# A change to a kernel

A Trainium2 kernel in Tile for eight cores. Each change is traced through the code before it is run; then its result is given, and at the end why.

## The inputs

From the reference program:

~~~python
kernel_name = 'mk_seq_preln_d1_jaxref_r8_f6f91c'
~~~

The reference program's inputs, by name, type and shape, before any split over the cores:

~~~text
L0_attn_x: bfloat16 [16, 256, 128]
L0_attn_Wd_q_w: bfloat16 [128, 64]
L0_attn_Wd_q_b: bfloat16 [64]
L0_attn_Wu_q_w: bfloat16 [64, 128]
L0_attn_Wu_q_b: bfloat16 [128]
L0_attn_Wq_r_w: bfloat16 [64, 128]
L0_attn_Wq_r_b: bfloat16 [128]
L0_attn_Wk_r_w: bfloat16 [128, 128]
L0_attn_Wk_r_b: bfloat16 [128]
L0_attn_Wd_kv_w: bfloat16 [128, 64]
L0_attn_Wd_kv_b: bfloat16 [64]
L0_attn_Wu_k_w: bfloat16 [64, 128]
L0_attn_Wu_k_b: bfloat16 [128]
L0_attn_Wu_v_w: bfloat16 [64, 128]
L0_attn_Wu_v_b: bfloat16 [128]
L0_attn_Wo_w: bfloat16 [128, 128]
L0_attn_Wo_b: bfloat16 [128]
L0_ffn_gate_w: bfloat16 [128, 24]
L0_ffn_gate_b: bfloat16 [24]
L0_ffn_w1: bfloat16 [24, 128, 512]
L0_ffn_b1: bfloat16 [24, 512]
L0_ffn_w2: bfloat16 [24, 512, 128]
L0_ffn_b2: bfloat16 [24, 128]
~~~

## The kernel

This version passes the check below.

~~~python
import numpy as np
import concourse.bass as bass
import concourse.tile as tile
from concourse import mybir
BF = mybir.dt.bfloat16
F32 = mybir.dt.float32
U32 = mybir.dt.uint32
I32 = mybir.dt.int32
F16 = mybir.dt.float16
ACT = mybir.ActivationFunctionType
ALU = mybir.AluOpType
AX = mybir.AxisListType
NE = 24
def input_shard_spec():
    return {"L0_attn_x": (("core_a", "core_b", "hbm"), None, None)}
def _tables():
    import ml_dtypes
    bf = ml_dtypes.bfloat16
    p = np.arange(128)
    ident = np.eye(128, dtype=np.float32)
    bones = (p[:, None] // 8 == p[None, :] // 8).astype(np.float32)
    sel = np.zeros((128, 128), np.float32)
    sel[p % 32 == 0, :] = 1.0
    mask = np.stack([((p // 8) % 4 == j) for j in range(4)], 1).astype(np.float32)
    pos = np.arange(256, dtype=np.float32)[:, None]
    ids = np.arange(64, dtype=np.float32)
    theta = (np.float32(10000.0) ** (-2.0 * ids) / 64).astype(np.float32)
    r = (pos * theta[None]).astype(np.float32)
    order = np.concatenate([np.arange(0, 256, 2), np.arange(1, 256, 2)])
    cos, sin = np.cos(r).T[:, order], np.sin(r).T[:, order]
    cs = np.zeros((128, 2, 256), np.float32)
    cs[0::2, 0] = cos
    cs[1::2, 0] = cos
    cs[0::2, 1] = -sin
    cs[1::2, 1] = sin
    iota = np.tile(np.arange(NE, dtype=np.float32)[None], (128, 1))
    half = np.stack([(p < 64), (p >= 64)], 1).astype(np.float32)
    f32c = np.concatenate([mask, iota, half], 1).astype(np.float32)
    lt = (p[:, None] < p[None, :]).astype(np.float32)
    ones = np.ones((128, 128), np.float32)
    le = np.where(p[:, None] < NE, np.tile(p[:, None].astype(np.float32), (1, 128)), 0.0)
    i64 = np.tile(np.arange(1, 65, dtype=np.float32)[None], (128, 1))
    i256 = np.tile(np.arange(1, 257, dtype=np.float32)[None], (128, 1))
    i8 = np.tile(np.arange(8, dtype=np.float32)[None], (128, 1))
    rr = np.zeros((128, 4, 12, 4), np.float32)
    rr[:, :, :, 0] = p[:, None, None]
    rr[:, :, :, 1] = 128.0 * np.arange(4)[None, :, None]
    bfa = ident.astype(bf)
    bfc = np.concatenate([bones, lt, ones, le, i64, i256, i8, rr.reshape(128, 192), sel], 1).astype(bf)
    i512 = np.tile(np.arange(512)[None], (128, 1)).astype(np.float16)
    return bfa, bfc, f32c, cs.astype(np.float16), i512
SAFE2 = (80.0 * 12.0) ** 2
NV = 8
def moe(nc, tc, cp, wp, d):
    I, lt, ones, le, i64, i256, i8c, half = (d[k] for k in ("I", "lt", "ones", "le", "i64", "i256", "i8c", "half"))
    Rt, cw, M12, Mk, gk, xn2, ident, i512, b1p, b2p, w1, w2, x1, mine = (d[k] for k in (
        "Rt", "cw", "M12", "Mk", "gk", "xn2", "ident", "i512", "b1p", "b2p", "w1", "w2", "x1", "mine"))
    V, T, S = nc.vector, nc.tensor, nc.scalar
    with tc.tile_pool(name="psX", bufs=2, space=bass.MemoryType.PSUM) as psX, \
            tc.tile_pool(name="psH", bufs=2, space=bass.MemoryType.PSUM) as psH, \
            tc.tile_pool(name="psY", bufs=1, space=bass.MemoryType.PSUM) as psY:
        prk = psX.tile([128, 4, NE], F32, tag="px", name="prk")
        for t in range(4):
            T.matmul(prk[:, t, :], lt, M12[:, t, 0:NE], start=True, stop=(t == 0))
            for u in range(t):
                T.matmul(prk[:, t, :], ones, M12[:, u, 0:NE], start=False, stop=(u == t - 1))
        pcn = psY.tile([128, 64], F32, tag="pi", name="pcn")
        for t in range(4):
            T.matmul(pcn[:, 0:1], M12[:, t, :], ones[:, 0:1], start=(t == 0), stop=(t == 3))
        rk1 = cp.tile([128, 4, NE], BF, name="rk1")
        V.scalar_tensor_tensor(rk1[:], prk[:], 1.0, M12[:, :, 0:NE], ALU.add, ALU.mult)
        nb = cp.tile([128, 2], F32, name="nb")
        V.tensor_scalar(nb[:, 0:1], pcn[:, 0:1], 1.0 / 32.0, -33.0 / 32.0 - 0.5 + 1.0 / 64.0, ALU.mult, ALU.add)
        V.tensor_scalar(nb[:, 0:1], nb[:, 0:1], 8388608.0, -8388608.0, ALU.add, ALU.add)
        V.tensor_scalar(nb[:, 0:1], nb[:, 0:1], 0.0, None, ALU.max)
        nbm = cp.tile([128, 1 + NE], BF, name="nbm")
        V.tensor_copy(nbm[:, 0:1], nb[:, 0:1])
        V.tensor_scalar(nbm[:, 1:], lt[:, 0:NE], nb[:, 0:1], None, ALU.mult)
        pst = psY.tile([128, 64], F32, tag="pi", name="pst")
        T.matmul(pst[:, 0:1], lt, nbm[:, 0:1], start=True, stop=True)
        T.matmul(pst[:, 1:1 + NE], ones, nbm[:, 1:], start=True, stop=True)
        T.matmul(pst[:, 32:33], ones, nbm[:, 0:1], start=True, stop=True)
        se = cp.tile([128, 2], F32, name="se")
        V.tensor_copy(se[:, 0:1], pst[:, 0:1])
        V.tensor_tensor(se[:, 1:2], pst[:, 0:1], nb[:, 0:1], ALU.add)
        ntot = cp.tile([128, 1], I32, name="ntot")
        V.tensor_scalar(ntot[:], pst[:, 32:33], float(-NV), 0.0, ALU.add, ALU.max)
        st63 = cp.tile([128, NE], F32, name="st63")
        V.tensor_scalar(st63[:], pst[:, 1:1 + NE], 32.0, -63.0, ALU.mult, ALU.add)
        Eb = cp.tile([128, NV], BF, name="Eb")
        Eb2 = cp.tile([128, NV], BF, name="Eb2")
        V.tensor_scalar(Eb2[:], i8c, se[:, 1:2], None, ALU.is_lt)
        V.scalar_tensor_tensor(Eb[:], i8c, se[:, 0:1], Eb2[:], ALU.is_ge, ALU.mult)
        pei = psY.tile([128, 64], F32, tag="pi", name="pei")
        T.matmul(pei[:, 0:NV], le, Eb[:], start=True, stop=True)
        eid = cp.tile([1, NV], I32, name="eid")
        V.tensor_copy(eid[:], pei[0:1, 0:NV])
        w1o = cp.tile([128, NV, 512], BF, name="w1o")
        w2o = cp.tile([128, NV, 4, 128], BF, name="w2o")
        for q in range(NV // 4):
            _, vals = nc.values_load_multi_w_load_instructions(eid[0:1, 4 * q:4 * q + 4], engines=[mybir.EngineType.SP], min_val=0, max_val=NE - 1,
                                                               skip_runtime_bounds_check_because="one-hot times iota of 24 is in 0..23")
            for k in range(4):
                nc.sync.dma_start(out=w1o[:, 4 * q + k, :], in_=I["w1"][bass.ds(vals[k], 1)].rearrange("o d f -> d (o f)"))
                nc.sync.dma_start(out=w2o[:, 4 * q + k], in_=I["w2"][bass.ds(vals[k], 1)].rearrange("o (p c) d -> p (o c) d", c=4))
        acc = psY.tile([128, 4, 128], F32, tag="acc", name="acc")
        tcw = psX.tile([128, 4, 128], BF, tag="px", name="tcw")
        for t in range(4):
            T.transpose(tcw[:, t, :], cw[:, t, :], ident)
        cwT = cp.tile([128, 4, 128], BF, name="cwT")
        V.tensor_copy(cwT[:], tcw[:])
        for t in range(4):
            T.matmul(acc[:, t, :], cwT[:, t, :], b2p[:], start=(t == 0), stop=True, skip_group_check=True)
        v1 = cp.tile([128, 4, NE], F32, name="v1")
        V.tensor_tensor(v1[:], prk[:], st63[:, None, :].to_broadcast([128, 4, NE]), ALU.add)
        V.scalar_tensor_tensor(v1[:], prk[:], 64.0, v1[:], ALU.is_ge, ALU.mult)
        pk = cp.tile([128, 8], F32, name="pk")
        v2 = cp.tile([128, 2, 4, NE], F32, name="v2")
        V.tensor_tensor(v2[:], Mk[:], v1[:, None].to_broadcast([128, 2, 4, NE]), ALU.mult)
        V.tensor_reduce(pk[:], v2[:].rearrange("p k t e -> p (k t) e"), AX.X, ALU.add)
        def ffn(nblk, bw, Ehot, w1f, w2f, xg, tokid, gate, base):
            per = nblk // 2
            hTs = []
            for G in range(2):
                ph = psH.tile([128, per, 4, bw], F32, tag="ph", name="ph")
                for c in range(4):
                    T.matmul(ph[:, :, c, :], b1p[:].rearrange("p (f c) -> p c f", c=4)[:, c, :], Ehot[:, G * per:(G + 1) * per, None].to_broadcast([128, per, bw]),
                             start=(c == 0), stop=True, skip_group_check=True)
                for i in range(per):
                    for c in range(4):
                        T.matmul(ph[:, i, c, :], w1f(G * per + i, c), xg[:, G * 128 + i * bw:G * 128 + (i + 1) * bw],
                                 start=False, stop=True, skip_group_check=True)
                hT = wp.tile([128, per, 4, bw], BF, tag="hT", name="hT", bufs=4)
                S.activation(hT[:], ph[:], ACT.Gelu)
                hTs.append(hT)
            py = psY.tile([128, 2, 128], F32, tag="py", name="py")
            for G in range(2):
                for i in range(per):
                    for c in range(4):
                        T.matmul(py[i * bw:(i + 1) * bw, G, :], hTs[G][:, i, c, :], w2f(G * per + i, c), start=(c == 0), stop=(c == 3),
                                 tile_position=(0, i * bw))
            yb = wp.tile([128, 2, 128], BF, tag="yb", name="yb")
            S.copy(yb[:], py[:])
            for G in range(2):
                C = wp.tile([128, 512], BF, tag="C", name="C", bufs=4)
                V.tensor_scalar(C[:], i512[:], tokid[:, G:G + 1], gate[:, G:G + 1], ALU.is_equal, ALU.mult)
                for t in range(4):
                    T.matmul(acc[:, t, :], C[:, t * 128:(t + 1) * 128], yb[:, G, :], start=False, stop=True, skip_group_check=True)
        w1v = w1[:].rearrange("p e (f c) -> p e c f", c=4)
        w1ov = w1o[:].rearrange("p e (f c) -> p e c f", c=4)
        for ch in range(6):
            Pm = wp.tile([128, 4, 4, 64], BF, tag="Pm", name="Pm", bufs=3)
            for t in range(4):
                V.tensor_tensor(Pm[:, t], i64[:, None, :].to_broadcast([128, 4, 64]), rk1[:, t, 4 * ch:4 * ch + 4, None].to_broadcast([128, 4, 64]), ALU.is_equal)
            px = psX.tile([128, 256], F32, tag="px", name="px")
            pi = psY.tile([128, 64], F32, tag="pi", name="pi")
            Pf = Pm[:].rearrange("p t e r -> p t (e r)")
            for t in range(4):
                T.matmul(px[:], xn2[:, t, :], Pf[:, t, :], start=(t == 0), stop=(t == 3))
            for G in range(2):
                for t in range(4):
                    T.matmul(pi[:, 4 * G:4 * G + 4], Pf[:, t, G * 128:(G + 1) * 128], Rt[:, t, 2 * ch + G, :], start=(t == 0), stop=(t == 3))
            xg = wp.tile([128, 256], BF, tag="xg", name="xg")
            V.tensor_copy(xg[:], px[:])
            inf = wp.tile([128, 2, 4], F32, tag="inf", name="inf")
            V.tensor_copy(inf[:], pi[:, 0:8].rearrange("p (g c) -> p g c", g=2))
            tg = wp.tile([128, 2, 2], F32, tag="tg", name="tg")
            V.tensor_tensor(tg[:, 0, :], inf[:, :, 0], inf[:, :, 1], ALU.add)
            V.tensor_scalar(tg[:, 1, :], inf[:, :, 2], half[:, 0:1], None, ALU.mult)
            V.scalar_tensor_tensor(tg[:, 1, :], inf[:, :, 3], half[:, 1:2], tg[:, 1, :], ALU.mult, ALU.add)
            ffn(4, 64, ident[:, 4 * ch:4 * ch + 4], lambda i, c: w1v[:, 4 * ch + i, c, :], lambda i, c: w2[:, 4 * ch + i, c, :], xg, tg[:, 0], tg[:, 1], 256 * ch)
        Po = wp.tile([128, 8, 256], BF, tag="Po", name="Po")
        for q in range(8):
            V.tensor_scalar(Po[:, q, :], i256, pk[:, q:q + 1], None, ALU.is_equal)
        Ro = cp.tile([128, 8, 4], BF, name="Ro")
        nc.gpsimd.tensor_copy(Ro[:, :, 0:2], Rt[:, :, 0, 0:2][:, None].to_broadcast([128, 2, 4, 2]))
        nc.gpsimd.tensor_copy(Ro[:, :, 2], gk[:].rearrange("p k t -> p (k t)"))
        px = psX.tile([128, 256], F32, tag="px", name="px")
        pi = psY.tile([128, 64], F32, tag="pi", name="pi")
        for q in range(8):
            T.matmul(px[:], xn2[:, q % 4, :], Po[:, q, :], start=(q == 0), stop=(q == 7))
        for G in range(2):
            for q in range(8):
                T.matmul(pi[:, 4 * G:4 * G + 3], Po[:, q, G * 128:(G + 1) * 128], Ro[:, q, 0:3], start=(q == 0), stop=(q == 7))
        xg = wp.tile([128, 256], BF, tag="xg", name="xg")
        V.tensor_copy(xg[:], px[:])
        tg = wp.tile([128, 2, 2], F32, tag="tg", name="tg")
        inf = wp.tile([128, 2, 4], F32, tag="inf", name="inf")
        V.tensor_copy(inf[:, :, 0:3], pi[:, 0:8].rearrange("p (g c) -> p g c", g=2)[:, :, 0:3])
        V.tensor_tensor(tg[:, 0, :], inf[:, :, 0], inf[:, :, 1], ALU.add)
        V.tensor_copy(tg[:, 1, :], inf[:, :, 2])
        ffn(NV, 32, Eb[:], lambda i, c: w1ov[:, i, c, :], lambda i, c: w2o[:, i, c, :], xg, tg[:, 0], tg[:, 1], 1536)
        V.tensor_tensor(mine[:], x1[:], acc[:], ALU.add)
def kernel(tc, ins, outs):
    nc = tc.nc
    I = {k.replace("L0_attn_", "").replace("L0_ffn_", ""): v for k, v in ins.items()}
    bfa_np, bfc_np, f32c_np, cs_np, i512_np = _tables()
    bfa_d = nc.inline_tensor(bfa_np, name="bfa")
    bfc_d = nc.inline_tensor(bfc_np, name="bfc")
    f32c_d = nc.inline_tensor(f32c_np, name="f32c")
    cs_d = nc.inline_tensor(cs_np, name="cs")
    i512_d = nc.inline_tensor(i512_np, name="i512")
    V, T, S, G = nc.vector, nc.tensor, nc.scalar, nc.gpsimd
    from contextlib import ExitStack
    with ExitStack() as st:
        cp = st.enter_context(tc.tile_pool(name="const", bufs=1))
        wp = st.enter_context(tc.tile_pool(name="work", bufs=2))
        def row(v):
            return v.rearrange("(o d) -> o d", o=1)
        WP = cp.tile([128, 3, 128], BF, name="WP")
        WC = cp.tile([128, 3, 128], BF, name="WC")
        wd = cp.tile([128, 128], BF, name="wd")
        BG = cp.tile([128, 128 + NE], BF, name="BG")
        b1p = cp.tile([128, 512], BF, name="b1p")
        b2p = cp.tile([128, 128], BF, name="b2p")
        nh = cp.tile([128, 4], F32, name="nh")
        M12 = cp.tile([128, 4, 128], BF, name="M12")
        cw = cp.tile([128, 4, 128], BF, name="cw")
        vaug = cp.tile([128, 4, 16, 9], BF, name="vaug")
        V.memset(WP[:, 2, :], 0.0)
        V.memset(nh[:, 0:2], -0.5)
        V.memset(nh[:, 2:4], float(np.e))
        V.memset(WP[64:128, 0, :], 0.0)
        V.memset(WC[:], 0.0)
        V.memset(BG[:], 0.0)
        V.memset(vaug[:], 1.0)
        for t_ in (M12, cw, b1p, b2p):
            V.memset(t_[:], 0.0)
        x_sb = cp.tile([128, 2, 2, 128], BF, name="x_sb")
        ident_t = cp.tile([128, 128], BF, name="ident_sb")
        cs = cp.tile([128, 2, 256], F16, name="cs_sb")
        f32c = cp.tile([128, 6 + NE], F32, name="f32c_sb")
        bfc = cp.tile([128, bfc_np.shape[1]], BF, name="bfc_sb")
        wo = cp.tile([128, 128], BF, name="wo")
        gw = cp.tile([128, NE], BF, name="gw")
        i512 = cp.tile([128, 512], F16, name="i512_sb")
        w1 = cp.tile([128, NE, 512], BF, name="w1")
        w2 = cp.tile([128, NE, 4, 128], BF, name="w2")
        SP = nc.sync
        SP.dma_start(out=x_sb[:, 0], in_=I["x"][0].rearrange("(p q) d -> p q d", q=2))
        S.dma_start(out=ident_t[:], in_=bfa_d[:, :])
        SP.dma_start(out=wd[:, 0:64], in_=I["Wd_q_w"][:, :])
        S.dma_start(out=wd[:, 64:128], in_=I["Wd_kv_w"][:, :])
        def brow(r, c0, c1, n):
            G.dma_start(out=WP[r:r + 1, 2, c0:c1], in_=row(I[n]))
        brow(0, 0, 64, "Wd_q_b")
        brow(0, 64, 128, "Wd_kv_b")
        SP.dma_start(out=WP[:, 1, :], in_=I["Wk_r_w"][:, :])
        S.dma_start(out=WP[0:64, 0, :], in_=I["Wq_r_w"][:, :])
        brow(4, 0, 128, "Wk_r_b")
        brow(2, 0, 128, "Wq_r_b")
        SP.dma_start(out=cs[:], in_=cs_d[:, :, :])
        S.dma_start(out=WC[0:64, 0, :], in_=I["Wu_q_w"][:, :])
        brow(3, 0, 128, "Wu_k_b")
        SP.dma_start(out=WC[64:128, 1, :], in_=I["Wu_k_w"][:, :])
        SP.dma_start(out=f32c[:], in_=f32c_d[:, :])
        SP.dma_start(out=x_sb[:, 1], in_=I["x"][1].rearrange("(p q) d -> p q d", q=2))
        SP.dma_start(out=WC[64:128, 2, :], in_=I["Wu_v_w"][:, :])
        SP.dma_start(out=bfc[:], in_=bfc_d[:, :])
        SP.dma_start(out=wo[:], in_=I["Wo_w"][:, :])
        SP.dma_start(out=gw[:], in_=I["gate_w"][:, :])
        SP.dma_start(out=b1p[0:NE, :], in_=I["b1"][:, :])
        SP.dma_start(out=b2p[0:NE, :], in_=I["b2"][:, :])
        SP.dma_start(out=i512[:], in_=i512_d[:, :])
        for q in range(6):
            e0 = q * 4
            SP.dma_start(out=w1[:, e0:e0 + 4, :], in_=I["w1"][e0:e0 + 4].rearrange("e d f -> d e f"))
            SP.dma_start(out=w2[:, e0:e0 + 4], in_=I["w2"][e0:e0 + 4].rearrange("e (p c) d -> p e c d", c=4))
        ident = ident_t[:]
        bones, lt, ones, le, i64, i256, i8c = (bfc[:, x:y] for x, y in ((0, 128), (128, 256), (256, 384), (384, 512), (512, 576), (576, 832), (832, 840)))
        rr = bfc[:, 840:1032].rearrange("p (t g c) -> p t g c", t=4, g=12)
        sel = bfc[:, 1032:1160]
        mask = f32c[:, 0:4]
        iota = f32c[:, 4:4 + NE]
        half = f32c[:, 4 + NE:6 + NE]
        Rt = cp.tile([128, 4, 12, 4], BF, name="Rt")
        Mk = cp.tile([128, 2, 4, NE], BF, name="Mk")
        gk = cp.tile([128, 2, 4], BF, name="gk")
        xn2 = cp.tile([128, 4, 128], BF, name="xn2")
        x1 = cp.tile([128, 4, 128], F32, name="x1")
        wsw = cp.tile([128, 3, 128], BF, name="wsw")
        s2 = WP[:].rearrange("p w (i two) -> p w i two", two=2)
        d2 = wsw[:].rearrange("p w (i two) -> p w i two", two=2)
        QT = cp.tile([128, 2, 256], BF, name="QT")
        KT = cp.tile([128, 2, 256], BF, name="KT")
        QM = cp.tile([128, 2, 4, 256], BF, name="QM")
        xn = cp.tile([128, 2, 2, 128], BF, name="xn")
        xnT = cp.tile([128, 2, 256], BF, name="xnT")
        ctT = cp.tile([128, 2, 256], BF, name="ctT")
        t12 = cp.tile([128, 2, 2, 2, 256], BF, name="t12")
        at = cp.tile([128, 2, 2, 4, 4, 8], BF, name="at")
        bnd = cp.tile([128, 2], F32, name="bnd")
        dummy = cp.tile([128, 1], F32, name="dummy")
        mv = cp.tile([128, 2, 2, 2], F32, name="mv")
        ve = cp.tile([128, 2, 2], F32, name="ve")
        vaug5 = vaug[:].rearrange("p t (g j) c -> p t g j c", j=4)
        D = bass.ds
        def ln_stats(src, w):
            for t in range(2):
                bs = wp.tile([128, 6], F32, tag="bs", name="bs", bufs=4)
                V.bn_stats(bs[:], src(t))
                V.bn_aggr(mv[:, w, t, :], bs[:])
            V.tensor_scalar(ve[:, w, :], mv[:, w, :, 1], 1e-5, None, ALU.add)
        def ln_apply(src, dst, w):
            rs = wp.tile([128, 2], F32, tag="rs", name="rs", bufs=4)
            G.tensor_tensor(rs[:], ve[:, w, :], nh[:, 0:2], ALU.pow)
            for t in range(2):
                V.tensor_scalar(dst(t), src(t), mv[:, w, t, 0:1], rs[:, t:t + 1], ALU.subtract, ALU.mult)
        ENG = mybir.EngineType
        with tc.tile_pool(name="psM", bufs=1, space=bass.MemoryType.PSUM) as psM, \
                tc.tile_pool(name="psO", bufs=1, space=bass.MemoryType.PSUM) as psO, \
                tc.tile_pool(name="psT", bufs=3, space=bass.MemoryType.PSUM) as psT:
            def m_tile(shape, dt, name):
                return psM.tile(shape, dt, tag="m", name=name)
            def bias(out, i, k, start):
                T.matmul(out, (WP, wsw)[k][:, 2, :], ident[:, i:i + 1].to_broadcast([128, 256]), start=start, stop=True, skip_group_check=True)
            def acc_mm(out, l, r, start=False):
                T.matmul(out, l, r, start=start, stop=True, skip_group_check=True)
            def evac(b, out, in_):
                if b == 0:
                    S.copy(out, in_)
                else:
                    V.tensor_copy(out, in_)
            fr = {}
            def F_tp(b):
                tp = m_tile([128, 2, 128], BF, "tp") if b else fr["tp0"]
                for t in range(2):
                    T.transpose(tp[:, t, :], xn[:, b, t, :], ident)
                V.tensor_copy(xnT[:, b], tp[:].rearrange("p a b -> p (a b)"))
            def F_ct(b, pct):
                bias(pct, 0, 0, True)
                acc_mm(pct, wd[:], xnT[:, b])
                evac(b, ctT[:, b], pct)
            def F_rk(b, prk):
                bias(prk[:, 0, :], 4, 0, True)
                bias(prk[:, 1, :], 4, 1, False)
                acc_mm(prk[:, 0, :], WP[:, 1, :], xnT[:, b])
                acc_mm(prk[:, 1, :], wsw[:, 1, :], xnT[:, b])
                V.tensor_tensor(t12[:, b, 1], prk, cs[:], ALU.mult)
            def F_rq(b, prq):
                bias(prq[:, 0, :], 2, 0, True)
                bias(prq[:, 1, :], 2, 1, False)
                acc_mm(prq[:, 0, :], WP[:, 0, :], ctT[:, b])
                acc_mm(prq[:, 1, :], wsw[:, 0, :], ctT[:, b])
                V.tensor_tensor(t12[:, b, 0], prq, cs[:], ALU.mult)
            def F_pc(b, pc):
                bias(pc[:, 1, :], 3, 0, True)
                acc_mm(pc[:, 1, :], WC[:, 1, :], ctT[:, b])
                bias(pc[:, 0, :], 1, 0, False)
                acc_mm(pc[:, 0, :], WC[:, 0, :], ctT[:, b])
                for s in range(2):
                    acc_mm(pc[:, 1, :], ident, t12[:, b, 1, s, :])
                for s in range(2):
                    acc_mm(pc[:, 0, :], ident, t12[:, b, 0, s, :])
                if b == 0:
                    V.tensor_scalar(QM[:, b, 0, :], pc[:, 0, :], mask[:, 0:1], None, ALU.mult)
                evac(b, KT[:, b], pc[:, 1, :])
                evac(b, QT[:, b], pc[:, 0, :])
                for j in range(1 if b == 0 else 0, 4):
                    V.tensor_scalar(QM[:, b, j, :], QT[:, b], mask[:, j:j + 1], None, ALU.mult)
            def F_v(b):
                pv = m_tile([128, 2, 128], F32, "pv")
                for t in range(2):
                    acc_mm(pv[:, t, :], ident[:, 5:6].to_broadcast([128, 128]), WP[:, 2, :], start=(t == 0))
                    acc_mm(pv[:, t, :], ctT[:, b, t * 128:(t + 1) * 128], WC[:, 2, :])
                V.tensor_copy(vaug[:, 2 * b:2 * b + 2, :, 0:8], pv[:].rearrange("p t (h d) -> p t h d", d=8))
            def bound(b):
                sq = wp.tile([128, 2, 256], BF, tag="sq", name="sq")
                G.tensor_tensor(sq[:, 0, :], QT[:, b], QT[:, b], ALU.mult)
                G.tensor_tensor(sq[:, 1, :], KT[:, b], KT[:, b], ALU.mult)
                pb = m_tile([128, 2, 256], F32, "pb")
                acc_mm(pb[:].rearrange("p a b -> p (a b)"), bones, sq[:].rearrange("p a b -> p (a b)"), start=True)
                mm = wp.tile([128, 2], F32, tag="mm", name="mm")
                V.tensor_reduce(mm[:], pb[:], AX.X, ALU.max)
                V.tensor_tensor(bnd[:, b:b + 1], mm[:, 0:1], mm[:, 1:2], ALU.mult)
            def st_mms(kt, qm, psts, nm=None):
                if nm is not None:
                    for g in range(4):
                        r = slice(32 * g, 32 * g + 32)
                        T.matmul(psts[g // 2][:, g % 2, :, :], sel[r, :], nm[r, None, :].to_broadcast([32, 2, 256]), start=True, stop=True, tile_position=(32 * g, 0))
                for kc in range(2):
                    for g in range(4):
                        r = slice(32 * g, 32 * g + 32)
                        T.matmul(psts[g // 2][:, g % 2, kc, :], kt[r, kc * 128:(kc + 1) * 128], qm[r, :], start=(nm is None and kc == 0), stop=True,
                                 tile_position=(32 * g, 0), skip_group_check=True)
            def st_tiles():
                return [psT.tile([128, 2, 2, 256], F32, tag="st", name="pst") for _ in range(2)]
            def exp_of(pst):
                pT = wp.tile([128, 2, 2, 256], BF, tag="pT", name="pT", bufs=4)
                S.activation(pT[:], pst[:], ACT.Exp, scale=1.0 / 12.0)
                return pT
            def pv_mms(pT, outs_, vs):
                for gi in range(2):
                    for qt in range(2):
                        for kc in range(2):
                            T.matmul(outs_(gi, qt), pT[:, gi, kc, qt * 128:(qt + 1) * 128], vs(gi, kc), start=(kc == 0), stop=(kc == 1))
            def norm(b, po):
                rec = wp.tile([128, 2, 16], F32, tag="rec", name="rec")
                V.reciprocal(rec[:], po[:, :, :, 8])
                V.tensor_tensor(at[:, b].rearrange("p q g j c -> p q (g j) c"), po[:, :, :, 0:8], rec[:, :, :, None].to_broadcast([128, 2, 16, 8]), ALU.mult)
            def T_o(b):
                ta = m_tile([128, 2, 128], BF, "ta")
                for qt in range(2):
                    T.transpose(ta[:, qt, :], at[:, D(b, 1), qt].rearrange("p o g j c -> p (o g j c)"), ident)
                aT = wp.tile([128, 2, 128], BF, tag="aT", name="aT")
                V.tensor_copy(aT[:], ta[:])
                return aT
            def T_w(b, aT):
                pw = m_tile([128, 2, 128], F32, "pw")
                for qt in range(2):
                    acc_mm(pw[:, qt, :], ident[:, 0:1].to_broadcast([128, 128]), BG[:, 0:128], start=(qt == 0))
                for qt in range(2):
                    acc_mm(pw[:, qt, :], aT[:, qt, :], wo[:])
                V.tensor_tensor(x1[:, D(2 * b, 2), :], pw[:], x_sb[:, D(b, 1)].rearrange("p o q d -> p (o q) d"), ALU.add)
                ln_stats(lambda t: x1[:, D(2 * b + t, 1), :].rearrange("p o d -> p (o d)"), 1)
            def T_n(b):
                ln_apply(lambda t: x1[:, D(2 * b + t, 1), :].rearrange("p o d -> p (o d)"), lambda t: xn2[:, D(2 * b + t, 1), :].rearrange("p o d -> p (o d)"), 1)
            def T_t(b):
                t2 = m_tile([128, 2, 128], BF, "t2")
                for t in range(2):
                    T.transpose(t2[:, t, :], xn2[:, D(2 * b + t, 1), :].rearrange("p o d -> p (o d)"), ident)
                xn2T = wp.tile([128, 2, 128], BF, tag="xn2T", name="xn2T")
                V.tensor_copy(xn2T[:], t2[:])
                return xn2T
            def T_g(b, xn2T):
                sl = D(2 * b, 2)
                pg = m_tile([128, 2, NE], F32, "pg")
                for t in range(2):
                    acc_mm(pg[:, t, :], ident[:, 0:1].to_broadcast([128, 128]), BG[:, 128:128 + NE], start=(t == 0))
                for t in range(2):
                    acc_mm(pg[:, t, :], xn2T[:, t, :], gw[:])
                m8 = wp.tile([128, 2, 8], F32, tag="m8", name="m8")
                i8 = wp.tile([128, 2, 8], U32, tag="i8", name="i8")
                sc = wp.tile([128, 2, NE], F32, tag="sc", name="sc")
                V.tensor_copy(sc[:], pg[:])
                for t in range(2):
                    V.max(m8[:, t, :], sc[:, t, :])
                dd = wp.tile([128, 2], F32, tag="dd", name="dd")
                V.tensor_tensor(dd[:], m8[:, :, 1], m8[:, :, 0], ALU.subtract)
                e2 = wp.tile([128, 2], F32, tag="e2", name="e2")
                G.tensor_tensor(e2[:], nh[:, 2:4], dd[:], ALU.pow)
                for t in range(2):
                    V.max_index(i8[:, t, :], m8[:, t, :], sc[:, t, :])
                i8f = wp.tile([128, 2, 2], F32, tag="i8f", name="i8f")
                V.tensor_copy(i8f[:].rearrange("p k t -> p t k"), i8[:, :, 0:2])
                for k in range(2):
                    V.tensor_tensor(Mk[:, k, sl, :], iota[:, None, :].to_broadcast([128, 2, NE]), i8f[:, k, :, None].to_broadcast([128, 2, NE]), ALU.is_equal)
                V.tensor_tensor(M12[:, sl, 0:NE], Mk[:, 0, sl, :], Mk[:, 1, sl, :], ALU.add)
                gt = wp.tile([128, 2, 2], F32, tag="gt", name="gt")
                V.tensor_scalar(gt[:, 0, :], e2[:], 1.0, None, ALU.add)
                V.reciprocal(gt[:, 0, :], gt[:, 0, :])
                V.tensor_tensor(gt[:, 1, :], gt[:, 0, :], e2[:], ALU.mult)
                V.tensor_copy(gk[:, :, sl], gt[:])
                cw2 = wp.tile([128, 2, 2, NE], BF, tag="cw2", name="cw2")
                V.tensor_tensor(cw2[:], Mk[:, :, sl, :], gk[:, :, sl, None].to_broadcast([128, 2, 2, NE]), ALU.mult)
                V.tensor_tensor(cw[:, sl, 0:NE], cw2[:, 0], cw2[:, 1], ALU.add)
                V.tensor_copy(Rt[:, sl, :, 2:4], cw[:, sl, 0:NE].rearrange("p t (g c) -> p t g c", c=2))
            with tc.manual_schedule(engines={ENG.PE, ENG.DVE, ENG.Activation, ENG.Pool}):
                S.activation(dummy[:], nh[:, 0:1], ACT.Exp)
                for w in range(2):
                    S.copy(d2[:, :, :, w], s2[:, :, :, 1 - w])
                ln_stats(lambda t: x_sb[:, 0, t, :], 0)
                ln_apply(lambda t: x_sb[:, 0, t, :], lambda t: xn[:, 0, t, :], 0)
                brow(1, 0, 128, "Wu_q_b")
                brow(5, 0, 128, "Wu_v_b")
                G.dma_start(out=BG[0:1, 0:128], in_=row(I["Wo_b"]))
                G.dma_start(out=BG[0:1, 128:128 + NE], in_=row(I["gate_b"]))
                pr0, pr1 = st_tiles()
                fr["tp0"] = m_tile([128, 2, 128], BF, "tp")
                F_tp(0)
                F_ct(0, pr1[:, 1, 0, :])
                F_rk(0, pr0[:, 0])
                F_rq(0, pr0[:, 1])
                F_pc(0, pr1[:, 0])
                ln_stats(lambda t: x_sb[:, 1, t, :], 0)
                ln_apply(lambda t: x_sb[:, 1, t, :], lambda t: xn[:, 1, t, :], 0)
                G.tensor_copy(Rt[:], rr)
                tiles, pTs, pos = {}, {}, {}
                def scores(p):
                    tiles[p] = st_tiles()
                    st_mms(KT[:, p // 4], QM[:, p // 4, p % 4], tiles[p])
                def pvs(p, gp):
                    b, j = p // 4, p % 4
                    if j == 0 and gp == 0:
                        pos[b] = psO.tile([128, 2, 16, 9], F32, tag="po", name="po")
                    pv_mms(pTs[p, gp], lambda gi, qt: pos[b][:, qt, 4 * (2 * gp + gi) + j, :], lambda gi, kc: vaug[:, 2 * b + kc, 4 * (2 * gp + gi) + j, :])
                scores(0)
                F_v(0)
                hold = {}
                def misc_tile():
                    return m_tile([128, 2, 256], F32, "pf")
                fill = {(0, 0): lambda: F_tp(1), (0, 1): lambda: F_ct(1, misc_tile()[:, 0]), (1, 0): lambda: F_rk(1, misc_tile()[:]), (1, 1): lambda: F_rq(1, misc_tile()[:]),
                        (2, 0): lambda: F_pc(1, misc_tile()[:]), (2, 1): lambda: F_v(1), (3, 1): lambda: bound(0),
                        (5, 0): lambda: hold.update(aT=T_o(0)), (5, 1): lambda: (T_w(0, hold["aT"]), T_n(0)), (6, 1): lambda: hold.update(xT=T_t(0)),
                        (7, 0): lambda: T_g(0, hold["xT"]), (4, 1): lambda: bound(1)}
                for p in range(8):
                    pTs[p, 0] = exp_of(tiles[p][0])
                    if p < 7:
                        scores(p + 1)
                    if (p, 0) in fill:
                        fill[p, 0]()
                    if p:
                        pvs(p - 1, 1)
                    if p == 4:
                        norm(0, pos[0])
                    pvs(p, 0)
                    pTs[p, 1] = exp_of(tiles[p][1])
                    if (p, 1) in fill:
                        fill[p, 1]()
                    if p == 5:
                        over = wp.tile([128, 2], BF, tag="over", name="over")
                        V.tensor_scalar(over[:], bnd[:], SAFE2, None, ALU.is_lt)
                        pf = m_tile([128, 2], F32, "pf")
                        acc_mm(pf[:], ones, over[:], start=True)
                        flag = cp.tile([1, 1], I32, name="flag")
                        fs = wp.tile([1, 1], F32, tag="fs", name="fs")
                        V.tensor_reduce(fs[:], pf[0:1, :], AX.X, ALU.add)
                        V.tensor_scalar(flag[:], fs[:], -1.0, 256.0, ALU.mult, ALU.add)
                pvs(7, 1)
                S.activation(dummy[:], nh[:, 0:1], ACT.Gelu)
                norm(1, pos[1])
                T_w(1, T_o(1))
            _, (unsafe,) = nc.values_load_multi_w_load_instructions(flag[0:1, 0:1], min_val=0, max_val=256, skip_runtime_bounds_check_because="a count of at most 256")
            with tc.If(unsafe > 0, preferred_fallthrough_block=False):
                with tc.For_i(0, 2) as b:
                    with tc.For_i(0, 4) as j:
                        qs = wp.tile([128, 256], BF, tag="qs", name="qs")
                        V.tensor_copy(qs[:], QM[:, D(b, 1), D(j, 1), :].rearrange("p a b c -> p (a b c)"))
                        ks = wp.tile([128, 256], BF, tag="ks", name="ks")
                        V.tensor_copy(ks[:], KT[:, D(b, 1), :].rearrange("p a c -> p (a c)"))
                        vs = wp.tile([128, 2, 4, 9], BF, tag="vs", name="vs")
                        V.tensor_copy(vs[:], vaug5[:, D(2 * b, 2), :, D(j, 1), :].rearrange("p t g o c -> p t g (o c)"))
                        mw = wp.tile([128, 2, 128], BF, tag="mw", name="mw")
                        V.memset(mw[:], 0.0)
                        for gp in range(2):
                            ps = psT.tile([128, 2, 2, 256], F32, tag="st", name="ps")
                            for qt in range(2):
                                for gi in range(2):
                                    g = 2 * gp + gi
                                    r = slice(32 * g, 32 * g + 32)
                                    T.matmul(ps[:, gi, qt, :], qs[r, qt * 128:(qt + 1) * 128], ks[r, :], start=True, stop=True, tile_position=(32 * g, 0))
                            V.tensor_reduce(mw[:].rearrange("p q (g c) -> p g q c", g=4)[:, 2 * gp:2 * gp + 2, :, 0], ps[:], AX.X, ALU.max, negate=True)
                        tm = m_tile([128, 2, 128], BF, "tm")
                        for qt in range(2):
                            T.transpose(tm[:, qt, :], mw[:, qt, :], ident)
                        nm = wp.tile([128, 256], BF, tag="nm", name="nm")
                        V.tensor_copy(nm[:], tm[:].rearrange("p a b -> p (a b)"))
                        psts = st_tiles()
                        st_mms(ks, qs, psts, nm)
                        po = psO.tile([128, 2, 4, 9], F32, tag="po", name="po")
                        for gp in range(2):
                            pv_mms(exp_of(psts[gp]), lambda gi, qt: po[:, qt, 2 * gp + gi, :], lambda gi, kc: vs[:, kc, 2 * gp + gi, :])
                        rec = wp.tile([128, 2, 4], F32, tag="recx", name="rec")
                        V.reciprocal(rec[:], po[:, :, :, 8])
                        V.tensor_tensor(at[:, D(b, 1), :, :, D(j, 1), :].rearrange("p o q g j c -> p (o q) g (j c)"), po[:, :, :, 0:8],
                                        rec[:, :, :, None].to_broadcast([128, 2, 4, 8]), ALU.mult)
                    T_w(b, T_o(b))
                    T_n(b)
                    T_g(b, T_t(b))
            T_n(1)
            T_g(1, T_t(1))
        mine = cp.tile([128, 4, 128], BF, name="mine")
        moe(nc, tc, cp, wp, dict(I=I, cw=cw, lt=lt, ones=ones, le=le, i64=i64, i256=i256, i8c=i8c, half=half, Rt=Rt, M12=M12, Mk=Mk, gk=gk, xn2=xn2,
                                 ident=ident, i512=i512, b1p=b1p, b2p=b2p, w1=w1, w2=w2, x1=x1, mine=mine))
        every = cp.tile([128, 8, 512], BF, name="every")
        with tc.collective(replica_groups=[list(range(8))], shared_outs=[every[:]], sems=1) as cc:
            (recv,) = cc.sems
            cc.remote_dma_broadcast_einops(every[:], mine[:].rearrange("p t d -> p (t d)"), remote_sem=recv, repeat="R p f -> S p R f")
            cc.wait_inc(recv, 16, acquire=[every[:]])
        oT = outs[0][:, :, :].rearrange("b (p q) d -> p b (q d)", q=2)
        for q in range(4):
            (nc.sync, nc.scalar)[q % 2].dma_start(out=oT[:, 4 * q:4 * q + 4], in_=every[:, 2 * q:2 * q + 2, :].rearrange("p r (b f) -> p (r b) f", b=2))
~~~

## The check

Each version is built for the chip and then run in the instruction-level simulator with its race detector on. The run must end, and the outputs must be finite and agree with the reference within bounds. A version can fail by a data race, a semaphore race, a deadlock, NaN or inf, wrong values, a read of memory that it has not written, or a refusal by the build. The simulator fills memory that was never written with NaN and refuses most reads of bytes that still belong to an earlier tile. Tile gives a tile its slot at its first write; tiles of one tag take their slots in the order in which the code first writes them, while other ready work may be reordered; a deadlock over slots is found when the kernel is built.

## Change 1, to the kernel above

~~~diff
--- before.py
+++ after.py
@@ -49,6 +49,7 @@
     bfc = np.concatenate([bones, lt, ones, le, i64, i256, i8, rr.reshape(128, 192), sel], 1).astype(bf)
     i512 = np.tile(np.arange(512)[None], (128, 1)).astype(np.float16)
     return bfa, bfc, f32c, cs.astype(np.float16), i512
+NWARM = 9
 SAFE2 = (80.0 * 12.0) ** 2
 NV = 8
 def moe(nc, tc, cp, wp, d):
@@ -207,8 +208,9 @@
         wp = st.enter_context(tc.tile_pool(name="work", bufs=2))
         def row(v):
             return v.rearrange("(o d) -> o d", o=1)
-        WP = cp.tile([128, 3, 128], BF, name="WP")
+        WP = cp.tile([128, 4, 128], BF, name="WP")
         WC = cp.tile([128, 3, 128], BF, name="WC")
+        BR = cp.tile([128, 4, 128], BF, name="BR")
         wd = cp.tile([128, 128], BF, name="wd")
         BG = cp.tile([128, 128 + NE], BF, name="BG")
         b1p = cp.tile([128, 512], BF, name="b1p")
@@ -217,14 +219,14 @@
         M12 = cp.tile([128, 4, 128], BF, name="M12")
         cw = cp.tile([128, 4, 128], BF, name="cw")
         vaug = cp.tile([128, 4, 16, 9], BF, name="vaug")
-        V.memset(WP[:, 2, :], 0.0)
+        V.memset(BR[:], 0.0)
+        V.memset(WP[:, 2:4, :], 0.0)
         V.memset(nh[:, 0:2], -0.5)
         V.memset(nh[:, 2:4], float(np.e))
         V.memset(WP[64:128, 0, :], 0.0)
         V.memset(WC[:], 0.0)
         V.memset(BG[:], 0.0)
-        V.memset(vaug[:], 1.0)
-        for t_ in (M12, cw, b1p, b2p):
+        for t_ in (M12, cw, b2p):
             V.memset(t_[:], 0.0)
         x_sb = cp.tile([128, 2, 2, 128], BF, name="x_sb")
         ident_t = cp.tile([128, 128], BF, name="ident_sb")
@@ -237,25 +239,24 @@
         w1 = cp.tile([128, NE, 512], BF, name="w1")
         w2 = cp.tile([128, NE, 4, 128], BF, name="w2")
         SP = nc.sync
+        def brow(q, out, n):
+            q.dma_start(out=out, in_=row(I[n]))
         SP.dma_start(out=x_sb[:, 0], in_=I["x"][0].rearrange("(p q) d -> p q d", q=2))
         S.dma_start(out=ident_t[:], in_=bfa_d[:, :])
         SP.dma_start(out=wd[:, 0:64], in_=I["Wd_q_w"][:, :])
         S.dma_start(out=wd[:, 64:128], in_=I["Wd_kv_w"][:, :])
-        def brow(r, c0, c1, n):
-            G.dma_start(out=WP[r:r + 1, 2, c0:c1], in_=row(I[n]))
-        brow(0, 0, 64, "Wd_q_b")
-        brow(0, 64, 128, "Wd_kv_b")
+        brow(G, WP[0:1, 3, :], "Wk_r_b")
+        brow(G, WP[0:1, 2, :], "Wq_r_b")
         SP.dma_start(out=WP[:, 1, :], in_=I["Wk_r_w"][:, :])
         S.dma_start(out=WP[0:64, 0, :], in_=I["Wq_r_w"][:, :])
-        brow(4, 0, 128, "Wk_r_b")
-        brow(2, 0, 128, "Wq_r_b")
+        brow(SP, BR[0:1, 0, 0:64], "Wd_q_b")
+        brow(S, BR[0:1, 0, 64:128], "Wd_kv_b")
         SP.dma_start(out=cs[:], in_=cs_d[:, :, :])
         S.dma_start(out=WC[0:64, 0, :], in_=I["Wu_q_w"][:, :])
-        brow(3, 0, 128, "Wu_k_b")
         SP.dma_start(out=WC[64:128, 1, :], in_=I["Wu_k_w"][:, :])
         SP.dma_start(out=f32c[:], in_=f32c_d[:, :])
+        SP.dma_start(out=WC[64:128, 2, :], in_=I["Wu_v_w"][:, :])
         SP.dma_start(out=x_sb[:, 1], in_=I["x"][1].rearrange("(p q) d -> p q d", q=2))
-        SP.dma_start(out=WC[64:128, 2, :], in_=I["Wu_v_w"][:, :])
         SP.dma_start(out=bfc[:], in_=bfc_d[:, :])
         SP.dma_start(out=wo[:], in_=I["Wo_w"][:, :])
         SP.dma_start(out=gw[:], in_=I["gate_w"][:, :])
@@ -278,7 +279,8 @@
         gk = cp.tile([128, 2, 4], BF, name="gk")
         xn2 = cp.tile([128, 4, 128], BF, name="xn2")
         x1 = cp.tile([128, 4, 128], F32, name="x1")
-        wsw = cp.tile([128, 3, 128], BF, name="wsw")
+        wsw = cp.tile([128, 4, 128], BF, name="wsw")
+        bc = cp.tile([128, 8], F32, name="bc")
         s2 = WP[:].rearrange("p w (i two) -> p w i two", two=2)
         d2 = wsw[:].rearrange("p w (i two) -> p w i two", two=2)
         QT = cp.tile([128, 2, 256], BF, name="QT")
@@ -312,57 +314,51 @@
                 tc.tile_pool(name="psT", bufs=3, space=bass.MemoryType.PSUM) as psT:
             def m_tile(shape, dt, name):
                 return psM.tile(shape, dt, tag="m", name=name)
-            def bias(out, i, k, start):
-                T.matmul(out, (WP, wsw)[k][:, 2, :], ident[:, i:i + 1].to_broadcast([128, 256]), start=start, stop=True, skip_group_check=True)
             def acc_mm(out, l, r, start=False):
                 T.matmul(out, l, r, start=start, stop=True, skip_group_check=True)
-            def evac(b, out, in_):
+            def evac(b, out, in_, c):
                 if b == 0:
-                    S.copy(out, in_)
+                    S.activation(out, in_, ACT.Identity, bias=bc[:, c:c + 1])
                 else:
-                    V.tensor_copy(out, in_)
+                    V.tensor_scalar(out, in_, bc[:, c:c + 1], None, ALU.add)
             fr = {}
             def F_tp(b):
-                tp = m_tile([128, 2, 128], BF, "tp") if b else fr["tp0"]
+                tp = m_tile([128, 2, 128], BF, "tp")
                 for t in range(2):
                     T.transpose(tp[:, t, :], xn[:, b, t, :], ident)
                 V.tensor_copy(xnT[:, b], tp[:].rearrange("p a b -> p (a b)"))
             def F_ct(b, pct):
-                bias(pct, 0, 0, True)
-                acc_mm(pct, wd[:], xnT[:, b])
-                evac(b, ctT[:, b], pct)
+                acc_mm(pct, wd[:], xnT[:, b], start=True)
+                evac(b, ctT[:, b], pct, 0)
+            def rope(b, w, pr):
+                for s in range(2):
+                    V.scalar_tensor_tensor(t12[:, b, w, s, :], pr[:, s, :], bc[:, 2 + 3 * w + s:3 + 3 * w + s], cs[:, s, :], ALU.add, ALU.mult)
             def F_rk(b, prk):
-                bias(prk[:, 0, :], 4, 0, True)
-                bias(prk[:, 1, :], 4, 1, False)
-                acc_mm(prk[:, 0, :], WP[:, 1, :], xnT[:, b])
+                acc_mm(prk[:, 0, :], WP[:, 1, :], xnT[:, b], start=True)
                 acc_mm(prk[:, 1, :], wsw[:, 1, :], xnT[:, b])
-                V.tensor_tensor(t12[:, b, 1], prk, cs[:], ALU.mult)
+                rope(b, 1, prk)
             def F_rq(b, prq):
-                bias(prq[:, 0, :], 2, 0, True)
-                bias(prq[:, 1, :], 2, 1, False)
-                acc_mm(prq[:, 0, :], WP[:, 0, :], ctT[:, b])
+                acc_mm(prq[:, 0, :], WP[:, 0, :], ctT[:, b], start=True)
                 acc_mm(prq[:, 1, :], wsw[:, 0, :], ctT[:, b])
-                V.tensor_tensor(t12[:, b, 0], prq, cs[:], ALU.mult)
-            def F_pc(b, pc):
-                bias(pc[:, 1, :], 3, 0, True)
-                acc_mm(pc[:, 1, :], WC[:, 1, :], ctT[:, b])
-                bias(pc[:, 0, :], 1, 0, False)
+                rope(b, 0, prq)
+            def F_pk(b, pc):
+                acc_mm(pc[:, 1, :], WC[:, 1, :], ctT[:, b], start=True)
                 acc_mm(pc[:, 0, :], WC[:, 0, :], ctT[:, b])
                 for s in range(2):
                     acc_mm(pc[:, 1, :], ident, t12[:, b, 1, s, :])
+            def F_pq(b, pc):
                 for s in range(2):
                     acc_mm(pc[:, 0, :], ident, t12[:, b, 0, s, :])
                 if b == 0:
-                    V.tensor_scalar(QM[:, b, 0, :], pc[:, 0, :], mask[:, 0:1], None, ALU.mult)
-                evac(b, KT[:, b], pc[:, 1, :])
-                evac(b, QT[:, b], pc[:, 0, :])
+                    V.tensor_scalar(QM[:, b, 0, :], pc[:, 0, :], bc[:, 1:2], mask[:, 0:1], ALU.add, ALU.mult)
+                evac(b, KT[:, b], pc[:, 1, :], 4)
+                evac(b, QT[:, b], pc[:, 0, :], 1)
                 for j in range(1 if b == 0 else 0, 4):
                     V.tensor_scalar(QM[:, b, j, :], QT[:, b], mask[:, j:j + 1], None, ALU.mult)
             def F_v(b):
                 pv = m_tile([128, 2, 128], F32, "pv")
                 for t in range(2):
-                    acc_mm(pv[:, t, :], ident[:, 5:6].to_broadcast([128, 128]), WP[:, 2, :], start=(t == 0))
-                    acc_mm(pv[:, t, :], ctT[:, b, t * 128:(t + 1) * 128], WC[:, 2, :])
+                    acc_mm(pv[:, t, :], ctT[:, b, t * 128:(t + 1) * 128], WC[:, 2, :], start=(t == 0))
                 V.tensor_copy(vaug[:, 2 * b:2 * b + 2, :, 0:8], pv[:].rearrange("p t (h d) -> p t h d", d=8))
             def bound(b):
                 sq = wp.tile([128, 2, 256], BF, tag="sq", name="sq")
@@ -403,7 +399,7 @@
                 for qt in range(2):
                     T.transpose(ta[:, qt, :], at[:, D(b, 1), qt].rearrange("p o g j c -> p (o g j c)"), ident)
                 aT = wp.tile([128, 2, 128], BF, tag="aT", name="aT")
-                V.tensor_copy(aT[:], ta[:])
+                V.tensor_scalar(aT[:], ta[:], bc[:, 7:8], None, ALU.add)
                 return aT
             def T_w(b, aT):
                 pw = m_tile([128, 2, 128], F32, "pw")
@@ -459,22 +455,35 @@
                 S.activation(dummy[:], nh[:, 0:1], ACT.Exp)
                 for w in range(2):
                     S.copy(d2[:, :, :, w], s2[:, :, :, 1 - w])
+                pr0, pr1 = st_tiles()
+                for _ in range(NWARM):
+                    acc_mm(pr0[:, 0].rearrange("p a b -> p (a b)"), M12[:, 0, :], M12[:].rearrange("p a b -> p (a b)"), start=True)
                 ln_stats(lambda t: x_sb[:, 0, t, :], 0)
                 ln_apply(lambda t: x_sb[:, 0, t, :], lambda t: xn[:, 0, t, :], 0)
-                brow(1, 0, 128, "Wu_q_b")
-                brow(5, 0, 128, "Wu_v_b")
-                G.dma_start(out=BG[0:1, 0:128], in_=row(I["Wo_b"]))
-                G.dma_start(out=BG[0:1, 128:128 + NE], in_=row(I["gate_b"]))
-                pr0, pr1 = st_tiles()
-                fr["tp0"] = m_tile([128, 2, 128], BF, "tp")
+                brow(G, BR[0:1, 2, :], "Wu_k_b")
+                brow(G, BR[0:1, 1, :], "Wu_q_b")
                 F_tp(0)
+                pb_ = pr1[:, 1, 1, :]
+                for c, (src, k) in enumerate(((BR, 0), (BR, 1), (WP, 2), (wsw, 2), (BR, 2), (WP, 3), (wsw, 3), (BR, 3))):
+                    if c in (0, 2, 3, 5, 6):
+                        acc_mm(pb_[:, c:c + 1], src[:, k, :], ident[:, 0:1], start=True)
+                V.tensor_copy(bc[:, 0:1], pb_[:, 0:1])
                 F_ct(0, pr1[:, 1, 0, :])
+                V.tensor_copy(bc[:, 2:4], pb_[:, 2:4])
+                V.tensor_copy(bc[:, 5:7], pb_[:, 5:7])
                 F_rk(0, pr0[:, 0])
                 F_rq(0, pr0[:, 1])
-                F_pc(0, pr1[:, 0])
-                ln_stats(lambda t: x_sb[:, 1, t, :], 0)
-                ln_apply(lambda t: x_sb[:, 1, t, :], lambda t: xn[:, 1, t, :], 0)
+                F_pk(0, pr1[:, 0])
+                for c, k in ((1, 1), (4, 2)):
+                    acc_mm(pb_[:, 8 + c:9 + c], BR[:, k, :], ident[:, 0:1], start=True)
+                V.tensor_copy(bc[:, 1:2], pb_[:, 9:10])
+                V.tensor_copy(bc[:, 4:5], pb_[:, 12:13])
+                F_pq(0, pr1[:, 0])
+                brow(G, BR[0:1, 3, :], "Wu_v_b")
+                V.memset(vaug[:], 1.0)
                 G.tensor_copy(Rt[:], rr)
+                brow(G, BG[0:1, 0:128], "Wo_b")
+                brow(G, BG[0:1, 128:128 + NE], "gate_b")
                 tiles, pTs, pos = {}, {}, {}
                 def scores(p):
                     tiles[p] = st_tiles()
@@ -486,15 +495,33 @@
                     pv_mms(pTs[p, gp], lambda gi, qt: pos[b][:, qt, 4 * (2 * gp + gi) + j, :], lambda gi, kc: vaug[:, 2 * b + kc, 4 * (2 * gp + gi) + j, :])
                 scores(0)
                 F_v(0)
+                ln_stats(lambda t: x_sb[:, 1, t, :], 0)
+                ln_apply(lambda t: x_sb[:, 1, t, :], lambda t: xn[:, 1, t, :], 0)
                 hold = {}
                 def misc_tile():
-                    return m_tile([128, 2, 256], F32, "pf")
-                fill = {(0, 0): lambda: F_tp(1), (0, 1): lambda: F_ct(1, misc_tile()[:, 0]), (1, 0): lambda: F_rk(1, misc_tile()[:]), (1, 1): lambda: F_rq(1, misc_tile()[:]),
-                        (2, 0): lambda: F_pc(1, misc_tile()[:]), (2, 1): lambda: F_v(1), (3, 1): lambda: bound(0),
-                        (5, 0): lambda: hold.update(aT=T_o(0)), (5, 1): lambda: (T_w(0, hold["aT"]), T_n(0)), (6, 1): lambda: hold.update(xT=T_t(0)),
-                        (7, 0): lambda: T_g(0, hold["xT"]), (4, 1): lambda: bound(1)}
+                    hold["m"] = m_tile([128, 2, 256], F32, "pf")
+                    return hold["m"]
+                def verdict():
+                    over = wp.tile([128, 2], BF, tag="over", name="over")
+                    V.tensor_scalar(over[:], bnd[:], SAFE2, None, ALU.is_lt)
+                    pf = m_tile([128, 2], F32, "pf")
+                    acc_mm(pf[:], ones, over[:], start=True)
+                    fs = wp.tile([1, 1], F32, tag="fs", name="fs")
+                    V.tensor_reduce(fs[:], pf[0:1, :], AX.X, ALU.add)
+                    V.tensor_scalar(flag[:], fs[:], -1.0, 256.0, ALU.mult, ALU.add)
+                def bv_col():
+                    pbv = m_tile([128, 1], F32, "pbv")
+                    acc_mm(pbv[:], BR[:, 3, :], ident[:, 0:1], start=True)
+                    V.tensor_copy(bc[:, 7:8], pbv[:])
+                flag = cp.tile([1, 1], I32, name="flag")
+                fill = {(0, 1): lambda: F_tp(1), (1, 0): lambda: F_ct(1, misc_tile()[:, 0]), (1, 1): lambda: F_rk(1, misc_tile()[:]), (2, 0): lambda: F_rq(1, misc_tile()[:]),
+                        (2, 1): lambda: F_pk(1, misc_tile()[:]), (3, -1): lambda: F_pq(1, hold["m"][:]), (3, 1): lambda: (F_v(1), bv_col()), (4, 0): lambda: bound(0),
+                        (4, 1): lambda: bound(1), (5, 0): lambda: verdict(), (5, 1): lambda: hold.update(aT=T_o(0)), (6, 0): lambda: (T_w(0, hold["aT"]), T_n(0)),
+                        (7, 0): lambda: hold.update(xT=T_t(0)), (7, 1): lambda: T_g(0, hold["xT"])}
                 for p in range(8):
                     pTs[p, 0] = exp_of(tiles[p][0])
+                    if (p, -1) in fill:
+                        fill[p, -1]()
                     if p < 7:
                         scores(p + 1)
                     if (p, 0) in fill:
@@ -507,15 +534,6 @@
                     pTs[p, 1] = exp_of(tiles[p][1])
                     if (p, 1) in fill:
                         fill[p, 1]()
-                    if p == 5:
-                        over = wp.tile([128, 2], BF, tag="over", name="over")
-                        V.tensor_scalar(over[:], bnd[:], SAFE2, None, ALU.is_lt)
-                        pf = m_tile([128, 2], F32, "pf")
-                        acc_mm(pf[:], ones, over[:], start=True)
-                        flag = cp.tile([1, 1], I32, name="flag")
-                        fs = wp.tile([1, 1], F32, tag="fs", name="fs")
-                        V.tensor_reduce(fs[:], pf[0:1, :], AX.X, ALU.add)
-                        V.tensor_scalar(flag[:], fs[:], -1.0, 256.0, ALU.mult, ALU.add)
                 pvs(7, 1)
                 S.activation(dummy[:], nh[:, 0:1], ACT.Gelu)
                 norm(1, pos[1])
~~~

### Trace

1. The hunks, in order.
 - `NWARM = 9` is a new constant.
 - `WP` grows to 4 blocks, and a new `BR` [128,4,128] appears.
 - Memsets: `BR[:]` and `WP[:, 2:4, :]` are added, `vaug` leaves, and `b1p` leaves the loop `for t_ in (M12, cw, b2p):`.
 - `brow` takes a queue and an output, the bias rows go to partition 0 of `WP` and `BR`, and the `Wu_v_w` load moves up.
 - `wsw` grows to 4 blocks, and `bc` [128,8] F32 is new.
 - `bias()` goes; `evac`, `rope`, `F_pk` and `F_pq` take bias from columns of `bc`.
 - `T_o` adds `bc[:, 7:8]`.
 - The manual schedule gains warm matmuls into `pr0`, column matmuls into `pr1[:, 1, 1, :]`, and a moved `vaug` memset.
 - `fill` is rearranged with a (3,-1) entry, and the verdict becomes a function.

2. Is `WP` written wholly before `d2[:, :, :, w]` is copied from it? Block 0: rows 64 to 127 by memset, rows 0 to 63 by `Wq_r_w`. Block 1: `Wk_r_w` on all 128 rows. Blocks 2 and 3: `V.memset(WP[:, 2:4, :], 0.0)`, then row 0 by `brow(G, WP[0:1, 2, :], "Wq_r_b")` and the matching line for block 3. These precede the copies in the code, so the tracked dependencies order them. Every byte has a writer.

3. Does each `bc` column hold the bias its reader expects? A column matmul with lhsT `src[:, k, :]` and rhs `ident[:, 0:1]` yields row 0 as a column; rows 1 to 127 of `BR` are zero. Column 0 is `BR` 0 (Wd_q and Wd_kv), 1 is `BR` 1 (Wu_q_b), 2 and 3 are Wq_r_b and its swap, 4 is `BR` 2 (Wu_k_b), 5 and 6 are Wk_r_b and its swap, 7 is `BR` 3 (Wu_v_b). `rope` uses `2 + 3 * w + s`: w=0 gives 2 and 3, w=1 gives 5 and 6. `evac` uses 0, 4 and 1. All eight are copied before use: `bc[:, 0:1]` before `F_ct`, 2:4 and 5:7 before `F_rk`, 1 and 4 before `F_pq`, 7 in `bv_col` at (3,1), ahead of `T_o(0)` at (5,1). The columns agree.

4. Does one `start=True` spoil a neighbour in the same bank? `pr1[:, 1]` is 512 F32, one 2 KiB bank holding both `pct` and `pb_`. The Trainium skill's PSUM page says `first_mm` clears bits across the bank, not data. Columns 0, 2, 3, 5 and 6 are one-shot writes, so their data stays when `F_ct` starts at columns 0 to 255. `pb_` columns 9 and 12 are also one-shot, and `pct` has been evacuated by then. The accumulation from `F_pk` to `F_pq` sits in `pr1[:, 0]`, the other bank, so the starts between them do not touch it. In `F_rk`, `prk[:, 0]` starts and clears the bank, so `prk[:, 1]` without start overwrites. No group is harmed.

5. Are the warm matmuls sound? `M12[:]` flattened is 512 columns and `pr0[:, 0]` is 2×256 F32, one bank. `M12` is zeroed beforehand. Their result is zeros, later overwritten by the start in `F_rk`. Nothing reads it.

6. Are the new operands legal? `S.activation(..., ACT.Identity, bias=bc[:, c:c + 1])` takes a per-partition SBUF bias. `V.tensor_scalar(QM..., bc[:, 1:2], mask[:, 0:1], ...)` has two F32 pointer scalars, one dtype, as required. `scalar_tensor_tensor` in `rope` has one PSUM tensor (`pr`) and one SBUF tensor (`cs`), so the limit of one PSUM input holds. These pass.

7. Can the single `m` slot stall? Order of first writes: `tp`, `pv`, `tp` at (0,1), `pf` at (1,0), (1,1), (2,0), (2,1). The (2,1) tile is held into (3,-1), and no `m_tile` is requested between; at p=3 only `exp_of` comes before `F_pq(1, hold["m"][:])`. Then `scores(4)` at p=3 follows `F_pq`, so `QM[:, 1]` and `KT[:, 1]` exist. At (3,1) come `pv`, then `pbv`, each read before the next. The later entries (bound, verdict, `ta`, `pw`, `t2`, `pg`) likewise each end with a read. PSUM holds 6 banks of `st`, 1 of `m` and 1 of `po`. `scores(0)` takes the third `st` slot and then `pr0`'s, whose last reader is `rope` in `F_rq`, earlier on DVE. No cycle appears.

8. Do values survive moving the V bias? `norm` divides by the summed weights, so adding Wu_v_b after normalisation equals adding it to V. After transposing, partition index is (g j c), head times 8 plus d, the same order as V's columns. `V.memset(vaug[:], 1.0)` comes before `F_v(0)`, which writes 0:8 and leaves column 8 at one. The algebra is intact.

9. Who now writes `b1p`? The tile is [128, 512]. The only remaining writer is `SP.dma_start(out=b1p[0:NE, :], in_=I["b1"][:, :])`, rows 0 to 23. The old loop `for t_ in (M12, cw, b1p, b2p):` zeroed rows 24 to 127; the new one names `M12, cw, b2p`. No other hunk adds a memset of `b1p`.
 The reader is `T.matmul(ph[:, :, c, :], b1p[:].rearrange("p (f c) -> p c f", c=4)[:, c, :], Ehot[...]...)`, which contracts over all 128 partitions.
 First trip, ch=0, G=0, c=0: Ehot is `ident[:, 0:2]`, whose rows 24 to 127 are zero. Zero does not protect, because NaN times 0 is NaN. Every one of the 128 output rows sums 104 NaN products.
 Middle trip, ch=3: `ident[:, 12:16]`, the same sum. Last call: `Eb` over 128 rows, the same.
 `cp` has one buffer and its tiles are not recycled, so rows 24 to 127 were never written and hold the simulator's NaN fill.

10. Where does that lead? `ph` is NaN, `S.activation(hT[:], ph[:], ACT.Gelu)` carries it, `py` and `yb` follow, and `acc` takes it through `C`; `mine` and every output row become NaN. Nothing masks it. The bytes belong to no earlier tile, so the refusal of a foreign tile's bytes does not apply; the fill shows itself as NaN.

11. `b2p` and `cw` are still zeroed, so `cwT` times `b2p` stays finite. `BG` is zeroed before its two row loads.

12. Weighing: the schedule, PSUM sharing and bias algebra hold. The dropped clearing of `b1p` rows 24 to 127 is met on every schedule at the first expert chunk. The underlying cause is a read of unwritten bytes, but with the NaN fill it is forecast to surface as NaN on the way to the output.

Verdict before the run: it produces NaN or inf (chance of passing: 3 in 100).

### Result

The version read memory that it had not written, or went out of bounds.

~~~text
concourse.bass_interp.WorkerFailure: Worker process crashed during simulation: 1 (exit code 1), 2 (exit code 1), 3 (exit code 1), 4 (exit code 1), 5 (exit code 1), 6 (exit code 1), 7 (exit code 1), 8 (exit code 1)
Worker 1 raised RuntimeError: Attempt to read data for sbuf tensor b1p_105 (id: 11) accessed memory that's partially uninitialized
(The other workers' errors are in this exception's `raised`, and on stderr.)
~~~

## Trying a fix

Step 9 found it: `b1p_105` in the message is `b1p`, and all eight workers crash on its unwritten rows 24 to 127. The read is refused before step 10's NaN spreads. The repair is to clear them; the loop precedes the `b1` load and keeps full-height matmuls.

~~~diff
--- before.py
+++ after.py
@@ -227,5 +227,5 @@
         V.memset(WC[:], 0.0)
         V.memset(BG[:], 0.0)
-        for t_ in (M12, cw, b2p):
+        for t_ in (M12, cw, b1p, b2p):
             V.memset(t_[:], 0.0)
         x_sb = cp.tile([128, 2, 2, 128], BF, name="x_sb")
~~~

The clearing covers all 128 rows of `b1p`, and the load of rows 0 to 23 follows it in the code, so the bias matmul reads only written bytes and adds zero from the other rows. No tile or PSUM bank is added. The risk left is a second fault that the crash hid, in the shared bank of `pr1` or the reordered `fill`. The trace holds in steps 4, 7 and 8, so that weighs little. Chance of passing: 88 in 100.

The patched version passed the check.

The run confirms that clearing `b1p` cures the fault; it proves no other hunk alone, and the patched version was not run on a chip. The patch gives up one dropped memset. Slicing `b1p` and `Ehot` to `0:NE` is another place, untested. "all eight workers crash on its unwritten rows" overstates: eight crashed, but only Worker 1's error is printed.

## Why change 1 failed

The deciding rule, no read of unwritten memory, comes from the task's check. Before the change, the clearing loop met it for the whole tile.

On a chip (not run) the effect is unclear. The code makes the matching rows of `Ehot` zero: `ident[:, 4 * ch:4 * ch + 4]` touches columns up to 23 only, and `Eb` is empty for rows 24 and above because their counts are zero. Finite leftovers would then add nothing, while a leftover NaN or infinity would spoil the sums.

The trace in hindsight. The cause was right, but the outcome was named wrongly: the forecast was NaN, while the run stopped at a refused read. Step 9 decided it, and its count of 104 rows holds.

Step 10 is false: "the fill shows itself as NaN". The message shows the simulator rejecting the read itself, so `ph` never received NaN. Step 12 repeats this with "forecast to surface as NaN". Step 9's "Every one of the 128 output rows sums 104 NaN products" falls with it: no such sum was formed.

Step 1 is false in "`F_pk` and `F_pq` take bias from columns of `bc`": only `F_pq` does, through `bc[:, 1:2]` and `evac`. `F_pk` reads no `bc`.

The patched version, which differs from the failing one only in the `b1p` memset, bears out the outcome of steps 2 to 8 as far as the check reaches.

To carry over. When a change takes a tile out of a clearing loop, compare the bytes its remaining writers fill with the bytes its readers take, which for a matmul include every partition it contracts over. Zeros in the other operand do not excuse unwritten rows under this check, and in this run the simulator refused the read before any NaN could spread.
